# A change to a kernel

A Trainium2 kernel in Tile for eight cores. Each change is traced through the code before it is run; then its result is given, and at the end why.

## The inputs

From the reference program:

~~~python
kernel_name = 'mk_audio_tower_d1_tok_audfeat256_r4_b3420e'
~~~

The reference program's inputs, by name, type and shape, before any split over the cores:

~~~text
x: bfloat16 [64, 256, 128]
L0_tok_filt: bfloat16 [8, 128]
L0_tok_W_k: bfloat16 [1024, 64]
L0_tok_b_k: bfloat16 [64]
L0_attn_x_mix: bfloat16 [6, 64]
L0_attn_W_r: bfloat16 [64, 64]
L0_attn_W_k: bfloat16 [64, 64]
L0_attn_W_v: bfloat16 [64, 64]
L0_attn_W_o: bfloat16 [64, 64]
L0_attn_A_w: bfloat16 [64, 64]
L0_attn_B_w: bfloat16 [64, 64]
L0_attn_b_w: bfloat16 [64]
L0_attn_A_a: bfloat16 [64, 64]
L0_attn_B_a: bfloat16 [64, 64]
L0_attn_b_a: bfloat16 [64]
L0_attn_A_g: bfloat16 [64, 128]
L0_attn_B_g: bfloat16 [128, 64]
L0_attn_k_k: bfloat16 [64]
L0_attn_k_a: bfloat16 [64]
L0_attn_r_k: bfloat16 [64]
L0_attn_gn_w: bfloat16 [64]
L0_attn_gn_b: bfloat16 [64]
L0_ffn_gamma: bfloat16 [64]
L0_ffn_beta: bfloat16 [64]
L0_ffn_Wr: bfloat16 [64, 8]
L0_ffn_br: bfloat16 [8]
L0_ffn_W1: bfloat16 [8, 64, 128]
L0_ffn_b1: bfloat16 [8, 128]
L0_ffn_W2: bfloat16 [8, 128, 64]
L0_ffn_b2: bfloat16 [8, 64]
~~~

## The kernel

This version passes the check below. Parts that the changes do not touch are left out, as marked.

~~~python
import numpy as np
import ml_dtypes
import concourse.bass as bass
from concourse import mybir
F32 = mybir.dt.float32
F16 = mybir.dt.float16
BF16 = mybir.dt.bfloat16
I32 = mybir.dt.int32
U16 = mybir.dt.uint16
ACT = mybir.ActivationFunctionType
OP = mybir.AluOpType
DECAY_SCALE = -0.6065306597126334
KSH = 56.0 * float(np.log(2.0))
NLEV = 7
def _bc(ap, dim, n):
    shape = list(ap.shape)
    shape[dim] = n
    return ap.broadcast_to(shape)
def input_shard_spec():
    return {"x": (("core_a", "core_b", "hbm"), None, None)}
def _consts():
    i = np.arange(128)
    ident = np.eye(128)
    half = (i[:, None] // 64) == (i[None, :] // 64)
    cblk = np.eye(128) - half / 64.0
    tri = (i[:, None] <= i[None, :]) * 1.0
# ... lines 27 to 32 left out
    cdup = np.tile(c64, (2, 2))
    idup = np.tile(np.eye(64), (2, 2))
    d8 = (i[:, None] // 8 == np.arange(8)[None, :]) * 1.0
    pack = np.concatenate([ident, cblk, tri, ones, blk, cdup, idup, avg2, d8], axis=1).astype(np.float16)
    strict = (i[:, None] < i[None, :]) * 1
    incl = (i[:, None] <= i[None, :]) * 1
    maskA = np.concatenate([strict, incl, strict, incl], axis=1).astype(np.uint16)
    lev = []
    for n in range(NLEV):
        s = 1 << n
        j = np.array([c for c in range(128) if (c // s) % 2 == 0])
        m = ((i[:, None] // (2 * s)) == (j[None, :] // (2 * s))) & ((i[:, None] // s) % 2 == 1)
        lev.append(m.astype(np.uint16))
    masks = np.concatenate([maskA] + lev, axis=1)
    return pack, masks
def kernel(tc, ins, outs):
    nc = tc.nc
    out = outs[0]
    pack, masks = _consts()
    c_pack = nc.inline_tensor(pack, name="cpack")
    c_id = nc.inline_tensor(np.eye(128).astype(ml_dtypes.bfloat16), name="cid")
    c_mask = nc.inline_tensor(masks, name="cmask")
    A = lambda n: ins["L0_attn_" + n]
    Fn = lambda n: ins["L0_ffn_" + n]
    x = ins["x"]
    SHARE = {"he0": ("big", 2), "he1": ("big", 2)}
    for a, b in (("og", "t1"), ("sqo", "sqk"), ("sqh", "sqk"), ("h2s", "asb"), ("yg", "tw"), ("repa", "rep"),
                 ("repo", "rep"), ("reph", "rep"), ("gt6", "gt"), ("gt7", "gt"), ("svb", "gt"), ("sq", "sqk"), ("repk", "sgt")):
        SHARE[a] = (b, 1)
    for j in range(8):
        SHARE[f"zs{j // 4}{j % 4}"] = ("zs", 3)
    for j, a in enumerate(("Vt", "ksb", "kf", "gsb")):
        SHARE[f"zq{j}"] = (a, 1)
    with tc.sbuf_pool(name="const", bufs=1) as cp, tc.sbuf_pool(name="work", bufs=1) as work, tc.psum_pool(
        name="ps0", bufs=3
    ) as pp0, tc.psum_pool(name="ps1", bufs=3) as pp1, tc.psum_pool(name="ps2", bufs=2) as pp2:
        pools = [pp0, pp1, pp2]
        def psq(q, shape, dt=F32):
            return pools[q].tile(shape, dt, name=f"ps{q}", tag=f"ps{q}")
        def ctile(shape, dt, name):
            return cp.tile(shape, dt, name=name)
        xtok = [ctile([128, 2, 4, 128], BF16, f"xtok{q}") for q in range(2)]
        def xload(q, eng):
            for hh in range(2):
                eng.dma_start(
                    out=xtok[q][:, hh], in_=x[4 * hh + 2 * q : 4 * hh + 2 * q + 2, :, :].flatten().rearrange("(p f) -> p f", p=128)
                )
        identb = ctile([128, 128], BF16, "identb")
# ... lines 81 to 83 left out
        NBIG = 7
        ident, cblk, tri, ones128, blkc, cdup, idup = (cpk[:, 128 * k : 128 * k + 128] for k in range(NBIG))
# ... lines 86 to 91 left out
        mk = ctile([128, 512 + 64 * NLEV], U16, "mk")
# ... lines 93 to 109 left out
        NA = 9
# ... lines 111 to 117 left out
        VN = [A("b_a"), A("k_k"), A("k_a"), A("r_k"), A("gn_w"), A("gn_b"), Fn("gamma"), Fn("beta")]
        NV = len(VN)
# ... lines 120 to 122 left out
        V_BA, V_KK, V_KA, V_RK, V_GW, V_GB, V_GAM, V_BET = range(NV)
        bwrow = ctile([128, 128], BF16, "bwrow")
# ... lines 125 to 133 left out
        Asb = [work.tile([128, 4, 8, 128], F16, name=f"Asb{q}", tag=f"big_{q}", bufs=2) for q in range(2)]
        Esb = [[[ctile([128, 4, 128], F16, f"Esb{q}{hh}_{n}") for n in range(NLEV)] for hh in range(2)] for q in range(2)]
        XX = [[ctile([128, 1152], F16, f"XX{q}{hh}") for hh in range(2)] for q in range(2)]
        S0 = [ctile([128, 2, 128], BF16, f"S0{q}") for q in range(2)]
        E2 = [ctile([128, 4, 130], BF16, f"E2{q}") for q in range(2)]
        hs = [ctile([128, 2, 258], F16, f"hs{q}") for q in range(2)]
        hcp = [ctile([128, 512], F16, f"hcp{q}") for q in range(2)]
        xnb = [ctile([128, 512], F16, f"xn{q}") for q in range(2)]
        ygs_ = [ctile([128, 512], F16, f"ygs{q}") for q in range(2)]
        c2 = lambda t: t[:, 0:496].rearrange("p (a b) -> p a b", a=2)
        ysb = [[ctile([128, 4, 64], BF16, f"ysb{q}{hh}") for hh in range(2)] for q in range(2)]
        wbd = ctile([128, 2, 8, 128], F16, "wbd")
        bd = ctile([128, 5, 128], F16, "bd")
        kc = ctile([128, 2], F32, "kc")
        nc.vector.memset(xT[0][:, :, 512:520], 0.0)
        nc.vector.memset(xT[1][:, :, 512:520], 0.0)
        nc.vector.memset(kc[:, 0:1], KSH)
        nc.vector.memset(kc[:, 1:2], -KSH)
        for q in range(2):
            nc.vector.memset(hs[q][:, :, 0:1], 0.0)
        act0 = ctile([128, 1], F32, "act0")
        nc.scalar.activation(act0[:], kc[:, 0:1], ACT.Tanh)
        nc.vector.memset(wbd[:], 0.0)
        nc.vector.memset(bd[:], 0.0)
        id8 = work.tile([128, 512], F16, name="id8", tag="ygb_1", bufs=1)
        v8 = lambda t: t.rearrange("p (k i) -> p k i", i=128)
        def fill(q, hh):
            eng = nc.vector if q == 0 else nc.gpsimd
            if hh == 0 and q == 0:
                nc.vector.tensor_copy(v8(id8[:]), _bc(identb[:].unsqueeze(1), 1, 4))
            for w in range(2):
                eng.tensor_copy(XX[q][hh][:, 512 * w : 512 * w + 512], id8[:])
            if q == 1:
                for m in range(1, 4):
                    nc.gpsimd.memset(Asb[1][:, m, 4 * hh : 4 * hh + 4], 0.0)
            for n in range(NLEV):
                eng.tensor_copy(Esb[q][hh][n][:], v8(id8[:]))
        filtT = ctile([128, 8], BF16, "filtT")
        wc = ctile([128, 8, 64], F16, "wc")
        def xtrans(q):
            for hh in range(2):
                tp = psq(q, [128, 4, 128], BF16)
                for j in range(4):
                    nc.tensor.transpose(tp[:, j], xtok[q][:, hh, j], identb[:])
                dst = xT[q][:, hh, 0:512].rearrange("d (p j) -> d j p", j=4)
                if hh == 0:
                    nc.vector.tensor_copy(dst, tp[:])
                else:
                    nc.scalar.copy(dst, tp[:])
        def wtq(q, shape, dt, name):
            tag, n = SHARE.get(name, (name, 1))
            return work.tile(shape, dt, name=f"{name}_{q}", tag=f"{tag}_{q}", bufs=n)
        reps = {}
        def rs_stats(q, sq, nm):
            st = psq(q, [128, 4, 2])
            for c in range(4):
                nc.tensor.matmul(st[:, c], lhsT=sq[:, 128 * c : 128 * c + 128], rhs=avg2[:], start=True, stop=True)
            return st
        def rs_steps(q, st, scale, eps, op, nm, wide=False):
            xx = wtq(q, [128, 8], F32, "nx" + nm)
            yy = wtq(q, [128, 8], F32, "ny" + nm)
            tt = wtq(q, [128, 8], F32, "nt" + nm)
            uu = wtq(q, [128, 8], F32, "nu" + nm)
            rep = wtq(q, [128, 4, 2, 64], F32 if wide else F16, "rep" + nm)
            reps[q, nm] = rep
            bb = lambda t: _bc(t[:].unsqueeze(2), 2, 64)
            V = nc.vector
            return [
                lambda: V.tensor_scalar(xx[:], st[:].rearrange("p a b -> p (a b)"), scale, eps, OP.mult, op),
                lambda: V.tensor_scalar(yy[:].bitcast(I32), xx[:].bitcast(I32), -0.5, 1597463007.0, OP.mult, OP.add),
                lambda: V.tensor_mul(tt[:], yy[:], yy[:]),
                lambda: V.tensor_mul(tt[:], tt[:], xx[:]),
                lambda: V.tensor_scalar(uu[:], tt[:], 0.375, -1.25, OP.mult, OP.add),
                lambda: V.tensor_mul(uu[:], uu[:], tt[:]),
                lambda: V.scalar_tensor_tensor(
                    rep[:].rearrange("p a b c -> p (a b) c"), bb(uu), 1.875, bb(yy), OP.add, OP.mult
                ),
            ]
        def rs_bcast(q, nm, wide=False):
            rep = reps[q, nm]
            bc = psq(q, [128, 512])
            for c in range(4):
                nc.tensor.matmul(
                    bc[:, 128 * c : 128 * c + 128], lhsT=rep[:, c].rearrange("p a b -> p (a b)"),
                    rhs=ident32[:] if wide else ident, start=True, stop=True,
                )
            return bc
        avg2 = ctile([128, 2], BF16, "avg2")
        vec8 = ctile([128, NA], F32, "vec8")
        h_ = [work.tile([128, 512], F16, name=f"h_{q}", tag=f"h_{q}", bufs=1) for q in range(2)]
        aaT = ctile([64, 64], BF16, "aaT")
        vcab = ctile([64, 2, 64], F16, "vcab")
        rm = ctile([64, 2], F32, "rm")
        wm = ctile([64, 2, 8, 64], F16, "wm")
        vec = ctile([128, NV], F32, "vec")
        nkk = ctile([128, 4], F32, "nkk")
        col = lambda k: vec[:, k : k + 1]
        bsf = ctile([64, 5, 64], F16, "bsf")
        rkbd = ctile([128, 128], F16, "rkbd")
        ident32 = ctile([128, 128], F32, "ident32")
        def conv_mm(q, hp, lo, hi):
            for k in range(lo, hi):
                hh, f = divmod(k, 8)
                nc.tensor.matmul(
                    hp[64 * hh : 64 * hh + 64], lhsT=wc[:, f], rhs=xT[q][:, hh, f : f + 512],
                    start=(f == 0), stop=(f == 7),
                )
        def relu(q, hp):
            nc.scalar.activation(h_[q][:], hp[:], ACT.Relu, bias=vec8[:, 8:9])
            nc.gpsimd.tensor_copy(c2(hcp[q]), h_[q][:].rearrange("p (a b) -> p a b", a=2)[:, :, 0:248])
        def center(q):
            hc = psq(q, [128, 512])
            nc.tensor.matmul(hc[:], lhsT=cblk, rhs=h_[q][:], start=True, stop=True)
            sq = wtq(q, [128, 512], BF16, "sq")
            nc.scalar.activation(sq[:], hc[:], ACT.Square)
            return sq
        def hsmul(q, bc):
            nc.vector.tensor_tensor(
                out=hs[q][:, :, 1:257], in0=h_[q][:].rearrange("p (a b) -> p a b", a=2),
                in1=bc[:].rearrange("p (a b) -> p a b", a=2), op=OP.mult,
            )
        def wmul(lo, hi, src):
            nc.vector.tensor_tensor(
                out=wm[:, 1, lo:hi], in0=src, in1=_bc(vec8[0:64, lo:hi].unsqueeze(2), 2, 64), op=OP.mult
            )
            nc.vector.tensor_sub(wm[:, 0, lo:hi], src, wm[:, 1, lo:hi])
        def wprod(d):
            wps = psq(2, [128, 8, 64])
            nc.tensor.matmul(
                wps[:].rearrange("p a b -> p (a b)"), lhsT=cdup[0:64], rhs=wm[:, d].rearrange("p a b -> p (a b)"),
                start=True, stop=True,
            )
            return wps
        def wstore(d, wps):
            nc.vector.tensor_copy(wbd[0:64, d, :, 0:64], wps[0:64])
            nc.scalar.copy(wbd[64:128, d, :, 64:128], wps[64:128])
        ET = mybir.EngineType
        with tc.manual_schedule(engines={ET.PE, ET.Activation, ET.DVE}):
            xtrans(0)
            fps = psq(1, [128, 8], BF16)
            nc.tensor.transpose(fps[:], filt[:], identb[0:8, 0:8])
            nc.vector.tensor_copy(filtT[:], fps[:])
            xtrans(1)
            nc.vector.tensor_tensor(out=wc[:], in0=wk[:], in1=_bc(filtT[:].unsqueeze(2), 2, 64), op=OP.mult)
            hp0 = psq(0, [128, 512])
            conv_mm(0, hp0, 0, 16)
            vps8 = psq(2, [128, NA], BF16)
            nc.tensor.transpose(vps8[:], vrowa[:], identb[0:NA, 0:NA])
            nc.vector.tensor_copy(vec8[:], vps8[:])
            relu(0, hp0)
            aps = psq(2, [64, 64], BF16)
            nc.tensor.transpose(aps[:], aat[:], identb[0:64, 0:64])
            nc.scalar.copy(aaT[:], aps[:])
            nc.vector.tensor_copy(avg2[:], avg2f)
            nc.vector.reduce_sum(rm[:, 0:1], wall[:, 3], axis=mybir.AxisListType.X)
            nc.vector.tensor_scalar(rm[:, 0:1], rm[:, 0:1], -1.0 / 64, None, OP.mult)
            nc.vector.tensor_scalar(vcab[:, 0], wall[:, 3], rm[:, 0:1], None, OP.add)
            wmul(0, 4, wall[:, 0:4])
            hp1 = psq(1, [128, 512])
            conv_mm(1, hp1, 0, 3)
            sq0 = center(0)
            abps = psq(2, [64, 64])
            nc.tensor.matmul(abps[:], lhsT=aaT[:], rhs=ba[:], start=True, stop=True)
            nc.scalar.copy(vcab[:, 1], abps[:])
            conv_mm(1, hp1, 3, 7)
            st0 = rs_stats(0, sq0, "a")
            stp = rs_steps(0, st0, 1.0, 1e-5, OP.add, "a")
            wmul(6, 8, wall[:, 6:8])
            wmul(4, 6, vcab[:])
            for f in stp:
                f()
            w0 = wprod(0)
            w1_ = wprod(1)
            conv_mm(1, hp1, 7, 11)
            bc0 = rs_bcast(0, "a")
            wstore(0, w0)
            hsmul(0, bc0)
            wstore(1, w1_)
            conv_mm(1, hp1, 11, 16)
            relu(1, hp1)
            vps = psq(2, [128, NV], BF16)
            nc.tensor.transpose(vps[:], vrow[:], identb[0:NV, 0:NV])
            nc.vector.tensor_copy(vec[:], vps[:])
            nc.vector.tensor_scalar(nkk[:, 0:1], col(V_KK), -1.0, None, OP.mult)
            nc.vector.tensor_scalar(nkk[:, 1:2], col(V_KA), -0.5, 1.0, OP.mult, OP.add)
            nc.vector.tensor_scalar(nkk[:, 2:3], col(V_KA), 0.5, None, OP.mult)
            nc.vector.tensor_scalar(nkk[:, 3:4], col(V_BA), 0.5, None, OP.mult)
            nc.vector.reduce_sum(rm[:, 1:2], bsrc[:, 3], axis=mybir.AxisListType.X)
            nc.vector.tensor_scalar(rm[:, 1:2], rm[:, 1:2], -1.0 / 64, None, OP.mult)
            nc.vector.tensor_copy(bsf[:, 0:4], bsrc[:, 0:4])
            nc.vector.tensor_scalar(bsf[:, 4], bsrc[:, 3], rm[:, 1:2], None, OP.add)
            bps_ = psq(2, [128, 5, 64])
            nc.tensor.matmul(
                bps_[:].rearrange("p a b -> p (a b)"), lhsT=idup[0:64], rhs=bsf[:].rearrange("p a b -> p (a b)"),
                start=True, stop=True,
            )
            nc.vector.tensor_copy(bd[0:64, :, 0:64], bps_[0:64])
            nc.scalar.copy(bd[64:128, :, 64:128], bps_[64:128])
            nc.vector.tensor_copy(ident32[:], ident)
        nc.gpsimd.tensor_scalar(rkbd[:], blkc, col(V_RK), 0.0, OP.mult, OP.add)
        def ln1(q):
            sq = center(q)
            st = rs_stats(q, sq, "a")
            for f in rs_steps(q, st, 1.0, 1e-5, OP.add, "a"):
                f()
            hsmul(q, rs_bcast(q, "a"))
        for q in range(2):
            nc.gpsimd.memset(Asb[q][:, 0], 0.0)
            nc.gpsimd.memset(S0[q][:], 0.0)
            nc.gpsimd.memset(E2[q][:, :, 0:1], 2.0**56)
        for m in range(1, 4):
            nc.gpsimd.memset(Asb[0][:, m], 0.0)
        for hh in range(2):
            sl = slice(64 * hh, 64 * hh + 64)
            nc.gpsimd.dma_start(out=w1[sl], in_=Fn("W1")[:, :, :].rearrange("e d h -> d e h"))
            nc.gpsimd.dma_start(out=wr[sl], in_=Fn("Wr")[:, :])
            nc.gpsimd.memset(w1bd[64 - 64 * hh : 128 - 64 * hh, hh], 0.0)
        nc.gpsimd.dma_start(out=w2[:], in_=Fn("W2")[:, :, :].rearrange("e h d -> h e d"))
        nc.gpsimd.dma_start(out=b1r[:], in_=Fn("b1")[:, :])
        nc.gpsimd.dma_start(out=brb[:], in_=_bc(Fn("br")[:].unsqueeze(0), 0, 128))
        nc.gpsimd.dma_start(out=b2r[:], in_=_bc(Fn("b2")[:, :].unsqueeze(0), 0, 8))
        for q in range(2):
            for t in (hcp[q], xnb[q], ygs_[q]):
                nc.gpsimd.memset(t[:, 496:512], 0.0)
        ffn = []
        def ffn_prep():
            for hh in range(2):
                sl = slice(64 * hh, 64 * hh + 64)
                nc.gpsimd.tensor_scalar(w1bd[sl, hh], w1[sl], vec[sl, V_GAM : V_GAM + 1], 0.0, OP.mult, OP.add)
            betb = ctile([128, 1], BF16, "betb")
            nc.vector.tensor_copy(betb[:], col(V_BET))
            bps = psq(2, [128, 8])
            for e in range(8):
                nc.tensor.matmul(bps[:, e : e + 1], lhsT=w1[0:64, e], rhs=betb[0:64], start=True, stop=True)
            b1ps = psq(2, [128, 8], BF16)
            nc.tensor.transpose(b1ps[:], b1r[:], identb[0:8, 0:8])
            b1s = ctile([128, 8], F32, "b1s")
            nc.vector.tensor_copy(b1s[:], b1ps[:])
            b1c = ctile([128, 8], F32, "b1c")
            nc.vector.tensor_tensor(out=b1c[:], in0=bps[:], in1=b1s[:], op=OP.add)
            betf = ctile([64, 128], BF16, "betf")
            nc.vector.tensor_copy(betf[:], _bc(betb[0:64], 1, 128))
            rps = psq(2, [128, 8])
            nc.tensor.matmul(rps[:], lhsT=betf[:], rhs=wr[0:64], start=True, stop=True)
            brc = ctile([128, 8], F32, "brc")
            nc.vector.tensor_tensor(out=brc[:], in0=rps[:], in1=brb[:], op=OP.add)
            wrbd = ctile([128, 2, 8], F16, "wrbd")
            nc.gpsimd.memset(wrbd[:], 0.0)
            for hh in range(2):
                sl = slice(64 * hh, 64 * hh + 64)
                nc.gpsimd.tensor_scalar(wrbd[sl, hh], wr[sl], vec[sl, V_GAM : V_GAM + 1], 0.0, OP.mult, OP.add)
            b2p = ctile([64, 8, 64], F16, "b2p")
            nc.gpsimd.tensor_tensor(
                out=b2p[:], in0=_bc(b2r[:].unsqueeze(1), 1, 8), in1=_bc(d8.unsqueeze(2), 2, 64), op=OP.mult
            )
            ffn.append((b1c, brc, wrbd, b2p))
        def stream(q):
            def ps(shape, dt=F32):
                return psq(q, shape, dt)
            def wt(shape, dt, name):
                tag, n = SHARE.get(name, (name, 1))
                return work.tile(shape, dt, name=f"{name}_{q}", tag=f"{tag}_{q}", bufs=n)
            def rsqrt_bc(sq, scale, eps, op, nm, wide=False):
                f = rs_stats(q, sq, nm)
                for step in rs_steps(q, f, scale, eps, op, nm, wide):
                    step()
                return rs_bcast(q, nm, wide)
            h = h_[q]
            def proj(k, pq=q):
                pr = psq(pq, [128, 2, 256])
                nc.tensor.matmul(pr[:], lhsT=wbd[:, 0, k], rhs=hs[q][:, :, 1:257], start=True, stop=False)
                nc.tensor.matmul(pr[:], lhsT=wbd[:, 1, k], rhs=hs[q][:, :, 0:256], start=False, stop=True)
                return pr[:].rearrange("p a b -> p (a b)")
            pw = proj(1)
            tw = wt([128, 512], F16, "tw")
            nc.scalar.activation(tw[:], pw, ACT.Tanh)
            pk = proj(2)
            ksb = wt([128, 512], F16, "ksb")
            nc.scalar.copy(ksb[:], pk)
            sqk = wt([128, 512], BF16, "sqk")
            nc.scalar.activation(sqk[:], pk, ACT.Square, scale=col(V_KK))
            p2 = ps([128, 4, 128])
            for c in range(4):
                nc.tensor.matmul(p2[:, c], lhsT=tw[:, 128 * c : 128 * c + 128], rhs=bd[:, 0], start=True, stop=False)
                nc.tensor.matmul(p2[:, c], lhsT=ones128, rhs=bwrow[:], start=False, stop=True)
            sgt = wt([128, 4, 128], F32, "sgt")
            nc.scalar.activation(sgt[:], p2[:], ACT.Tanh, scale=0.5)
            sg = wt([128, 4, 128], F16, "sg")
            nc.vector.tensor_scalar(sg[:], sgt[:], 0.5, 0.5, OP.mult, OP.add)
            cum = ps([128, 4, 128])
            for c in range(4):
                nc.tensor.matmul(cum[:, c], lhsT=sg[:, c], rhs=tri, start=True, stop=True)
            E3 = wt([128, 512], BF16, "E3")
            nc.scalar.activation(E2[q][:, :, 1:129], cum[:], ACT.Exp, bias=kc[:, 0:1], scale=DECAY_SCALE)
            nc.scalar.activation(
                E3[:], cum[:].rearrange("p a b -> p (a b)"), ACT.Exp, bias=kc[:, 1:2], scale=-DECAY_SCALE
            )
            yield
            pa = proj(5)
            ath = wt([128, 512], F16, "ath")
            nc.scalar.activation(ath[:], pa, ACT.Tanh, bias=nkk[:, 3:4], scale=0.5)
            bck = rsqrt_bc(sqk, 64.0, 1e-24, OP.max, "k", wide=True)
            kkn = wt([128, 512], F16, "kkn")
            nc.vector.scalar_tensor_tensor(kkn[:], ksb[:], nkk[:, 0:1], bck[:], OP.mult, OP.mult)
            asb = wt([128, 512], F16, "asb")
            nc.vector.tensor_scalar(asb[:], ath[:], -0.5, -0.5, OP.mult, OP.add)
            t1 = wt([128, 512], F16, "t1")
            nc.vector.tensor_scalar(t1[:], ath[:], nkk[:, 2:3], nkk[:, 1:2], OP.mult, OP.add)
            aab = wt([128, 512], F16, "aab")
            nc.vector.tensor_mul(aab[:], kkn[:], asb[:])
            kf = wt([128, 512], F16, "kf")
            nc.vector.tensor_mul(kf[:], ksb[:], t1[:])
            bt = wt([128, 512], BF16, "bt")
            kt = wt([128, 512], BF16, "kt")
            ar = wt([128, 4, 2, 128], BF16, "ar")
            v4 = lambda t: t.rearrange("p (a b) -> p a b", a=4)
            nc.vector.tensor_mul(bt[:], aab[:], E3[:])
            nc.vector.tensor_mul(ar[:, :, 0], v4(kkn[:]), E2[q][:, :, 0:128])
            nc.vector.tensor_mul(kt[:], kf[:], E3[:])
            pr = proj(0)
            nc.vector.tensor_mul(ar[:, :, 1], v4(pr), E2[q][:, :, 1:129])
            def pairs(m, hh, pq):
                sl = slice(64 * hh, 64 * hh + 64)
                am = psq(pq, [128, 4, 128])
                src = bt if m < 2 else kt
                for c in range(2):
                    for p in range(2):
                        cg = 2 * p + c
                        nc.tensor.matmul(
                            am[:, 2 * c + p], lhsT=src[sl, 128 * cg : 128 * cg + 128], rhs=ar[sl, cg, m % 2],
                            start=True, stop=True,
                        )
                msk = _bc(mk[:, 128 * m : 128 * m + 128].unsqueeze(1), 1, 4)
                nc.vector.copy_predicated(Asb[q][:, m, 4 * hh : 4 * hh + 4], msk, am[:])
            pairs(0, 0, q)
            pairs(0, 1, q)
            rk = wt([128, 512], F16, "rk")
            nc.vector.tensor_mul(rk[:], pr, kf[:])
            yield
            side = sidework(q, proj, (rk, bt, kt), pairs)
            aux = {}
            def level(n, hh):
                s = 1 << n
                X = XX[q][hh]
                hv = lambda t, two: t.rearrange("p (a two s) -> p a two s", two=2, s=s)[:, :, two]
                pe = ps([128, 256])
                xh = hv(X[:, 0:512], 0)
                ns = 64 // s
                for b in range(4):
                    nc.tensor.matmul(
                        pe[:, 64 * b : 64 * b + 64], lhsT=Asb[q][:, 0, 4 * hh + b], rhs=xh[:, ns * b : ns * b + ns],
                        start=True, stop=True,
                    )
                E = Esb[q][hh][n][:].rearrange("p k i -> p (k i)")
                msk = _bc(mk[:, 512 + 64 * n : 576 + 64 * n].unsqueeze(1), 1, 4)
                eh = hv(E, 0)
                e4 = Esb[q][hh][n][:].rearrange("p k (a two s) -> p k a two s", two=2, s=s)[:, :, :, 0]
                nc.vector.copy_predicated(
                    e4, msk.rearrange("p k (a s) -> p k a s", s=s), pe[:].rearrange("p (k a s) -> p k a s", k=4, s=s)
                )
                last = n == NLEV - 1
                pxt = ps([128, 2, 256])
                xth = hv(X[:, 512:1024], 1)
                if not last:
                    for b in range(4):
                        nc.tensor.matmul(
                            pxt[:, 0, 64 * b : 64 * b + 64], lhsT=X[:, 512 + 128 * b : 640 + 128 * b],
                            rhs=eh[:, ns * b : ns * b + ns], start=True, stop=True,
                        )
                for b in range(4):
                    nc.tensor.matmul(
                        pxt[:, 1, 64 * b : 64 * b + 64], lhsT=E[:, 128 * b : 128 * b + 128],
                        rhs=xth[:, ns * b : ns * b + ns], start=True, stop=True,
                    )
                if last:
                    nc.scalar.copy(xth, pxt[:, 1].rearrange("p (a s) -> p a s", s=s))
                else:
                    w = X[:, 0 : 2 * (512 + s)].rearrange("p (w z) -> p w z", w=2)[:, :, 0:512]
                    w = w.rearrange("p w (a two s) -> p w a two s", two=2, s=s)[:, :, :, 0]
                    nc.scalar.copy(w, pxt[:].rearrange("p w (a s) -> p w a s", s=s))
# ... lines 514 to 595 left out
            def tok(ap, j):
                return ap.rearrange("k (t j) -> k t j", j=4)[:, :, j]
            NT = 128
            heb = {}
            ypb = {}
            def z1(hh, es):
                if hh not in heb:
                    heb[hh] = wt([128, 8, 512], BF16, f"he{hh}")
                sl = slice(64 * hh, 64 * hh + 64)
                for e in es:
                    zp = ps([128, 512])
                    nc.tensor.matmul(zp[:], lhsT=w1bd[:, hh, e], rhs=xnf, start=True, stop=True)
                    nc.scalar.activation(heb[hh][:, e], zp[:], ACT.Gelu, bias=b1c[:, e : e + 1])
# ... lines 609 to 686 left out
            def zexp(e):
                for j in range(4):
                    nc.tensor.matmul(
                        zq[j][:, e], lhsT=tok(heb[1][:, e], j), rhs=w2[:, e], start=True, stop=True
                    )
# ... lines 692 to 702 left out
            zsq = [wt([NT, 8, 64], F16, f"zq{j}") for j in range(4)]
            def zmul(j, lo, hi):
                nc.vector.tensor_tensor(
                    out=zsq[j][:, lo:hi], in0=zq[j][:, lo:hi], in1=_bc(wf[:, 4 + j, lo:hi].unsqueeze(2), 2, 64),
                    op=OP.mult,
                )
# ... lines 709 to 727 left out
        def sidework(q, proj_, rk, pairs):
            def ps(shape, dt=F32):
                return psq(2, shape, dt)
            def wt(shape, dt, name):
                tag, n = SHARE.get(name, (name, 1))
                return work.tile(shape, dt, name=f"{name}_{q}", tag=f"{tag}_{q}", bufs=n)
            def proj(k):
                return proj_(k, 2)
            bt, kt = rk[1], rk[2]
# ... lines 737 to 789 left out
            ggw = wt([128, 512], F16, "ggw")
            nc.gpsimd.tensor_scalar(ggw[:], gsb[:], col(V_GW), 0.0, OP.mult, OP.add)
            yield {"ggw": ggw}
            pv = proj(3)
            vsb = wt([128, 512], F16, "vsb")
            nc.scalar.copy(vsb[:], pv)
            yield {}
            sps = ps([128, 512])
            nc.tensor.matmul(sps[:], lhsT=rkbd[:], rhs=rk[0][:], start=True, stop=True)
            sv = wt([128, 512], F16, "sv")
            nc.vector.tensor_mul(sv[:], sps[:], vsb[:])
            svb = wt([128, 512], F16, "svb")
            nc.gpsimd.tensor_scalar(svb[:], sv[:], 1.0, col(V_GB), OP.mult, OP.add)
            ygb = wt([128, 512], F16, "ygb")
            nc.gpsimd.tensor_mul(ygb[:], svb[:], gsb[:])
            yield {"ygb": ygb}
        live = [stream(0), stream(1)]
        def run(q, n):
            for _ in range(n):
                if next(live[q], None) is not None:
                    pass
        run(0,1)
        fill(0, 0)
        fill(0, 1)
        ln1(1)
        run(0, 2)
        ffn_prep()
        run(1, 2)
        fill(1, 0)
        fill(1, 1)
        run(0, 3)
        run(1, 2)
        run(0, 4)
        run(1, 4)
        run(0, 4)
        run(1, 7)
        run(0, 100)
        run(1, 100)
        every = [[ctile([128, 8, 256], BF16, f"every{q}{hh}") for hh in range(2)] for q in range(2)]
        ov = out[:, :, :].rearrange("(r g s) t c -> g r (s t c)", r=8, g=4).rearrange("g r (p f) -> g p r f", p=124)
        order = [(0, 0), (0, 1), (1, 0), (1, 1)]
        with tc.collective(
            replica_groups=[list(range(8))], shared_outs=[every[q][hh][:] for q, hh in order], sems=4
        ) as cc:
# ... lines 834 to 840 left out
        for k, (q, hh) in enumerate(order):
            eng = (nc.sync, nc.scalar)[k % 2]
            eng.dma_start(out=ov[2 * hh + q], in_=every[q][hh][0:124])
~~~

## The check

Each version is built for the chip and then run in the instruction-level simulator with its race detector on. The run must end, and the outputs must be finite and agree with the reference within bounds. A version can fail by a data race, a semaphore race, a deadlock, NaN or inf, wrong values, a read of memory that it has not written, or a refusal by the build. The simulator fills memory that was never written with NaN and refuses most reads of bytes that still belong to an earlier tile. Tile gives a tile its slot at its first write; tiles of one tag take their slots in the order in which the code first writes them, while other ready work may be reordered; a deadlock over slots is found when the kernel is built.

## Change 1, to the kernel above

~~~diff
--- before.py
+++ after.py
@@ -52,6 +52,7 @@
     c_pack = nc.inline_tensor(pack, name="cpack")
     c_id = nc.inline_tensor(np.eye(128).astype(ml_dtypes.bfloat16), name="cid")
     c_mask = nc.inline_tensor(masks, name="cmask")
+    c_fill = nc.inline_tensor(np.tile(np.eye(128), (1, 8)).astype(np.float16), name="cfill")
     A = lambda n: ins["L0_attn_" + n]
     Fn = lambda n: ins["L0_ffn_" + n]
     x = ins["x"]
@@ -145,6 +146,8 @@
         wbd = ctile([128, 2, 8, 128], F16, "wbd")
         bd = ctile([128, 5, 128], F16, "bd")
         kc = ctile([128, 2], F32, "kc")
+        dum = work.tile([128, 512], F16, name="dum", tag="ygb_1", bufs=1)
+        nc.vector.memset(dum[:], 0.0)
         nc.vector.memset(xT[0][:, :, 512:520], 0.0)
         nc.vector.memset(xT[1][:, :, 512:520], 0.0)
         nc.vector.memset(kc[:, 0:1], KSH)
@@ -155,31 +158,30 @@
         nc.scalar.activation(act0[:], kc[:, 0:1], ACT.Tanh)
         nc.vector.memset(wbd[:], 0.0)
         nc.vector.memset(bd[:], 0.0)
-        id8 = work.tile([128, 512], F16, name="id8", tag="ygb_1", bufs=1)
-        v8 = lambda t: t.rearrange("p (k i) -> p k i", i=128)
-        def fill(q, hh):
-            eng = nc.vector if q == 0 else nc.gpsimd
-            if hh == 0 and q == 0:
-                nc.vector.tensor_copy(v8(id8[:]), _bc(identb[:].unsqueeze(1), 1, 4))
-            for w in range(2):
-                eng.tensor_copy(XX[q][hh][:, 512 * w : 512 * w + 512], id8[:])
-            if q == 1:
-                for m in range(1, 4):
-                    nc.gpsimd.memset(Asb[1][:, m, 4 * hh : 4 * hh + 4], 0.0)
-            for n in range(NLEV):
-                eng.tensor_copy(Esb[q][hh][n][:], v8(id8[:]))
+        def fill(q, n):
+            for hh in range(2):
+                if n < 0:
+                    nc.sync.dma_start(out=XX[q][hh][:, 0:1024], in_=c_fill[:, :])
+                else:
+                    nc.sync.dma_start(out=Esb[q][hh][n][:], in_=c_fill[:, 0:512].rearrange("p (k i) -> p k i", k=4))
+        def warm(n):
+            wp = psq(2, [128, 512])
+            for _ in range(n):
+                nc.tensor.matmul(wp[:], lhsT=dum[:, 0:128], rhs=dum[:], start=True, stop=True)
         filtT = ctile([128, 8], BF16, "filtT")
         wc = ctile([128, 8, 64], F16, "wc")
         def xtrans(q):
+            tps = []
             for hh in range(2):
                 tp = psq(q, [128, 4, 128], BF16)
                 for j in range(4):
                     nc.tensor.transpose(tp[:, j], xtok[q][:, hh, j], identb[:])
+                tps.append(tp)
+            return tps
+        def xcopy(q, tps, engs):
+            for hh in range(2):
                 dst = xT[q][:, hh, 0:512].rearrange("d (p j) -> d j p", j=4)
-                if hh == 0:
-                    nc.vector.tensor_copy(dst, tp[:])
-                else:
-                    nc.scalar.copy(dst, tp[:])
+                (nc.vector.tensor_copy if engs[hh] == "v" else nc.scalar.copy)(dst, tps[hh][:])
         def wtq(q, shape, dt, name):
             tag, n = SHARE.get(name, (name, 1))
             return work.tile(shape, dt, name=f"{name}_{q}", tag=f"{tag}_{q}", bufs=n)
@@ -233,7 +235,7 @@
         ident32 = ctile([128, 128], F32, "ident32")
         def conv_mm(q, hp, lo, hi):
             for k in range(lo, hi):
-                hh, f = divmod(k, 8)
+                f, hh = divmod(k, 2)
                 nc.tensor.matmul(
                     hp[64 * hh : 64 * hh + 64], lhsT=wc[:, f], rhs=xT[q][:, hh, f : f + 512],
                     start=(f == 0), stop=(f == 7),
@@ -265,16 +267,115 @@
             )
             return wps
         def wstore(d, wps):
-            nc.vector.tensor_copy(wbd[0:64, d, :, 0:64], wps[0:64])
+            nc.scalar.copy(wbd[0:64, d, :, 0:64], wps[0:64])
             nc.scalar.copy(wbd[64:128, d, :, 64:128], wps[64:128])
+        P = [{}, {}]
+        def proj_q(q, k, pq):
+            pr = psq(pq, [128, 2, 256])
+            nc.tensor.matmul(pr[:], lhsT=wbd[:, 0, k], rhs=hs[q][:, :, 1:257], start=True, stop=False)
+            nc.tensor.matmul(pr[:], lhsT=wbd[:, 1, k], rhs=hs[q][:, :, 0:256], start=False, stop=True)
+            return pr[:].rearrange("p a b -> p (a b)")
+        def pairs_q(q, m, hh, pq):
+            sl = slice(64 * hh, 64 * hh + 64)
+            am = psq(pq, [128, 4, 128])
+            src = P[q]["bt"] if m < 2 else P[q]["kt"]
+            ar = P[q]["ar"]
+            for c in range(2):
+                for p in range(2):
+                    cg = 2 * p + c
+                    nc.tensor.matmul(
+                        am[:, 2 * c + p], lhsT=src[sl, 128 * cg : 128 * cg + 128], rhs=ar[sl, cg, m % 2],
+                        start=True, stop=True,
+                    )
+            msk = _bc(mk[:, 128 * m : 128 * m + 128].unsqueeze(1), 1, 4)
+            nc.vector.copy_predicated(Asb[q][:, m, 4 * hh : 4 * hh + 4], msk, am[:])
+        v4 = lambda t: t.rearrange("p (a b) -> p a b", a=4)
+        def s_w(q):
+            pw = proj_q(q, 1, q)
+            tw = P[q]["tw"] = wtq(q, [128, 512], F16, "tw")
+            nc.scalar.activation(tw[:], pw, ACT.Tanh)
+        def s_k(q):
+            pk = proj_q(q, 2, q)
+            sqk = P[q]["sqk"] = wtq(q, [128, 512], BF16, "sqk")
+            nc.scalar.activation(sqk[:], pk, ACT.Square, scale=col(V_KK))
+            ksb = P[q]["ksb"] = wtq(q, [128, 512], F16, "ksb")
+            nc.scalar.copy(ksb[:], pk)
+        def s_p2(q):
+            tw = P[q]["tw"]
+            p2 = psq(q, [128, 4, 128])
+            for c in range(4):
+                nc.tensor.matmul(p2[:, c], lhsT=tw[:, 128 * c : 128 * c + 128], rhs=bd[:, 0], start=True, stop=False)
+                nc.tensor.matmul(p2[:, c], lhsT=ones128, rhs=bwrow[:], start=False, stop=True)
+            sgt = P[q]["sgt"] = wtq(q, [128, 4, 128], F32, "sgt")
+            nc.scalar.activation(sgt[:], p2[:], ACT.Tanh, scale=0.5)
+        def s_sg(q):
+            sg = P[q]["sg"] = wtq(q, [128, 4, 128], F16, "sg")
+            nc.vector.tensor_scalar(sg[:], P[q]["sgt"][:], 0.5, 0.5, OP.mult, OP.add)
+            cum = P[q]["cum"] = psq(q, [128, 4, 128])
+            for c in range(4):
+                nc.tensor.matmul(cum[:, c], lhsT=sg[:, c], rhs=tri, start=True, stop=True)
+        def s_exp(q):
+            cum = P[q]["cum"]
+            E3 = P[q]["E3"] = wtq(q, [128, 512], BF16, "E3")
+            nc.scalar.activation(
+                E3[:], cum[:].rearrange("p a b -> p (a b)"), ACT.Exp, bias=kc[:, 1:2], scale=-DECAY_SCALE
+            )
+            nc.scalar.activation(E2[q][:, :, 1:129], cum[:], ACT.Exp, bias=kc[:, 0:1], scale=DECAY_SCALE)
+        def s_a(q):
+            pa = proj_q(q, 5, q)
+            ath = wtq(q, [128, 512], F16, "ath")
+            nc.scalar.activation(ath[:], pa, ACT.Tanh, bias=nkk[:, 3:4], scale=0.5)
+            asb = P[q]["asb"] = wtq(q, [128, 512], F16, "asb")
+            nc.gpsimd.tensor_scalar(asb[:], ath[:], -0.5, -0.5, OP.mult, OP.add)
+            t1 = P[q]["t1"] = wtq(q, [128, 512], F16, "t1")
+            nc.gpsimd.tensor_scalar(t1[:], ath[:], nkk[:, 2:3], nkk[:, 1:2], OP.mult, OP.add)
+        def s_st(q):
+            st = rs_stats(q, P[q]["sqk"], "k")
+            P[q]["nk"] = rs_steps(q, st, 64.0, 1e-24, OP.max, "k", wide=True)
+        def s_nk(q, lo, hi):
+            for f in P[q]["nk"][lo:hi]:
+                f()
+        def s_bck(q):
+            P[q]["bck"] = rs_bcast(q, "k", True)
+        def s_kf(q):
+            kf = P[q]["kf"] = wtq(q, [128, 512], F16, "kf")
+            nc.vector.tensor_mul(kf[:], P[q]["ksb"][:], P[q]["t1"][:])
+        def s_kkn(q):
+            D = P[q]
+            kkn = D["kkn"] = wtq(q, [128, 512], F16, "kkn")
+            nc.vector.scalar_tensor_tensor(kkn[:], D["ksb"][:], nkk[:, 0:1], D["bck"][:], OP.mult, OP.mult)
+            aab = wtq(q, [128, 512], F16, "aab")
+            nc.vector.tensor_mul(aab[:], kkn[:], D["asb"][:])
+            bt = D["bt"] = wtq(q, [128, 512], BF16, "bt")
+            nc.vector.tensor_mul(bt[:], aab[:], D["E3"][:])
+            ar = D["ar"] = wtq(q, [128, 4, 2, 128], BF16, "ar")
+            nc.vector.tensor_mul(ar[:, :, 0], v4(kkn[:]), E2[q][:, :, 0:128])
+        def s_pr(q):
+            P[q]["pr"] = proj_q(q, 0, q)
+        def s_kt(q):
+            kt = P[q]["kt"] = wtq(q, [128, 512], BF16, "kt")
+            nc.vector.tensor_mul(kt[:], P[q]["kf"][:], P[q]["E3"][:])
+        def s_ar1(q):
+            D = P[q]
+            nc.vector.tensor_mul(D["ar"][:, :, 1], v4(D["pr"]), E2[q][:, :, 1:129])
+            rk = D["rk"] = wtq(q, [128, 512], F16, "rk")
+            nc.vector.tensor_mul(rk[:], D["pr"], D["kf"][:])
+        for q in range(2):
+            nc.gpsimd.memset(Asb[q][:, 0].bitcast(F32), 0.0)
+            nc.gpsimd.memset(S0[q][:], 0.0)
+            nc.gpsimd.memset(E2[q][:, :, 0:1], 2.0**56)
         ET = mybir.EngineType
         with tc.manual_schedule(engines={ET.PE, ET.Activation, ET.DVE}):
-            xtrans(0)
+            warm(5)
+            tp0 = xtrans(0)
             fps = psq(1, [128, 8], BF16)
             nc.tensor.transpose(fps[:], filt[:], identb[0:8, 0:8])
             nc.vector.tensor_copy(filtT[:], fps[:])
-            xtrans(1)
+            xcopy(0, tp0, "vs")
+            tp1 = xtrans(1)
             nc.vector.tensor_tensor(out=wc[:], in0=wk[:], in1=_bc(filtT[:].unsqueeze(2), 2, 64), op=OP.mult)
+            xcopy(1, tp1, "vs")
+            warm(4)
             hp0 = psq(0, [128, 512])
             conv_mm(0, hp0, 0, 16)
             vps8 = psq(2, [128, NA], BF16)
@@ -283,34 +384,37 @@
             relu(0, hp0)
             aps = psq(2, [64, 64], BF16)
             nc.tensor.transpose(aps[:], aat[:], identb[0:64, 0:64])
-            nc.scalar.copy(aaT[:], aps[:])
+            nc.vector.tensor_copy(aaT[:], aps[:])
+            hp1 = psq(1, [128, 512])
+            conv_mm(1, hp1, 0, 4)
             nc.vector.tensor_copy(avg2[:], avg2f)
+            nc.vector.tensor_copy(ident32[:], ident)
             nc.vector.reduce_sum(rm[:, 0:1], wall[:, 3], axis=mybir.AxisListType.X)
             nc.vector.tensor_scalar(rm[:, 0:1], rm[:, 0:1], -1.0 / 64, None, OP.mult)
             nc.vector.tensor_scalar(vcab[:, 0], wall[:, 3], rm[:, 0:1], None, OP.add)
             wmul(0, 4, wall[:, 0:4])
-            hp1 = psq(1, [128, 512])
-            conv_mm(1, hp1, 0, 3)
             sq0 = center(0)
             abps = psq(2, [64, 64])
             nc.tensor.matmul(abps[:], lhsT=aaT[:], rhs=ba[:], start=True, stop=True)
-            nc.scalar.copy(vcab[:, 1], abps[:])
-            conv_mm(1, hp1, 3, 7)
+            nc.vector.tensor_copy(vcab[:, 1], abps[:])
+            conv_mm(1, hp1, 4, 10)
             st0 = rs_stats(0, sq0, "a")
             stp = rs_steps(0, st0, 1.0, 1e-5, OP.add, "a")
             wmul(6, 8, wall[:, 6:8])
             wmul(4, 6, vcab[:])
+            w0 = wprod(0)
+            w1_ = wprod(1)
+            conv_mm(1, hp1, 10, 16)
+            relu(1, hp1)
+            wstore(0, w0)
             for f in stp:
                 f()
-            w0 = wprod(0)
-            w1_ = wprod(1)
-            conv_mm(1, hp1, 7, 11)
             bc0 = rs_bcast(0, "a")
-            wstore(0, w0)
+            wstore(1, w1_)
+            sq1 = center(1)
+            st1 = rs_stats(1, sq1, "a")
+            stp1 = rs_steps(1, st1, 1.0, 1e-5, OP.add, "a")
             hsmul(0, bc0)
-            wstore(1, w1_)
-            conv_mm(1, hp1, 11, 16)
-            relu(1, hp1)
             vps = psq(2, [128, NV], BF16)
             nc.tensor.transpose(vps[:], vrow[:], identb[0:NV, 0:NV])
             nc.vector.tensor_copy(vec[:], vps[:])
@@ -327,22 +431,54 @@
                 bps_[:].rearrange("p a b -> p (a b)"), lhsT=idup[0:64], rhs=bsf[:].rearrange("p a b -> p (a b)"),
                 start=True, stop=True,
             )
+            s_w(0)
             nc.vector.tensor_copy(bd[0:64, :, 0:64], bps_[0:64])
             nc.scalar.copy(bd[64:128, :, 64:128], bps_[64:128])
-            nc.vector.tensor_copy(ident32[:], ident)
+            s_k(0)
+            for f in stp1:
+                f()
+            bc1 = rs_bcast(1, "a")
+            s_p2(0)
+            s_st(0)
+            hsmul(1, bc1)
+            s_nk(0, 0, 6)
+            s_a(0)
+            s_sg(0)
+            s_w(1)
+            s_nk(0, 6, 7)
+            s_exp(0)
+            s_bck(0)
+            s_k(1)
+            s_p2(1)
+            s_kf(0)
+            s_kkn(0)
+            s_st(1)
+            s_pr(0)
+            s_a(1)
+            s_nk(1, 0, 2)
+            s_sg(1)
+            s_nk(1, 2, 6)
+            pairs_q(0, 0, 0, 0)
+            pairs_q(0, 0, 1, 0)
+            s_nk(1, 6, 7)
+            s_exp(1)
+            s_bck(1)
+            s_kt(0)
+            s_ar1(0)
+            s_kf(1)
+            s_kkn(1)
+            s_pr(1)
+            pairs_q(1, 0, 0, 1)
+            pairs_q(1, 0, 1, 1)
+            s_kt(1)
+            s_ar1(1)
         nc.gpsimd.tensor_scalar(rkbd[:], blkc, col(V_RK), 0.0, OP.mult, OP.add)
-        def ln1(q):
-            sq = center(q)
-            st = rs_stats(q, sq, "a")
-            for f in rs_steps(q, st, 1.0, 1e-5, OP.add, "a"):
-                f()
-            hsmul(q, rs_bcast(q, "a"))
+        for n in range(-1, NLEV):
+            for q in range(2):
+                fill(q, n)
         for q in range(2):
-            nc.gpsimd.memset(Asb[q][:, 0], 0.0)
-            nc.gpsimd.memset(S0[q][:], 0.0)
-            nc.gpsimd.memset(E2[q][:, :, 0:1], 2.0**56)
-        for m in range(1, 4):
-            nc.gpsimd.memset(Asb[0][:, m], 0.0)
+            for m in range(1, 4):
+                nc.gpsimd.memset(Asb[q][:, m].bitcast(F32), 0.0)
         for hh in range(2):
             sl = slice(64 * hh, 64 * hh + 64)
             nc.gpsimd.dma_start(out=w1[sl], in_=Fn("W1")[:, :, :].rearrange("e d h -> d e h"))
@@ -399,77 +535,11 @@
                     step()
                 return rs_bcast(q, nm, wide)
             h = h_[q]
-            def proj(k, pq=q):
-                pr = psq(pq, [128, 2, 256])
-                nc.tensor.matmul(pr[:], lhsT=wbd[:, 0, k], rhs=hs[q][:, :, 1:257], start=True, stop=False)
-                nc.tensor.matmul(pr[:], lhsT=wbd[:, 1, k], rhs=hs[q][:, :, 0:256], start=False, stop=True)
-                return pr[:].rearrange("p a b -> p (a b)")
-            pw = proj(1)
-            tw = wt([128, 512], F16, "tw")
-            nc.scalar.activation(tw[:], pw, ACT.Tanh)
-            pk = proj(2)
-            ksb = wt([128, 512], F16, "ksb")
-            nc.scalar.copy(ksb[:], pk)
-            sqk = wt([128, 512], BF16, "sqk")
-            nc.scalar.activation(sqk[:], pk, ACT.Square, scale=col(V_KK))
-            p2 = ps([128, 4, 128])
-            for c in range(4):
-                nc.tensor.matmul(p2[:, c], lhsT=tw[:, 128 * c : 128 * c + 128], rhs=bd[:, 0], start=True, stop=False)
-                nc.tensor.matmul(p2[:, c], lhsT=ones128, rhs=bwrow[:], start=False, stop=True)
-            sgt = wt([128, 4, 128], F32, "sgt")
-            nc.scalar.activation(sgt[:], p2[:], ACT.Tanh, scale=0.5)
-            sg = wt([128, 4, 128], F16, "sg")
-            nc.vector.tensor_scalar(sg[:], sgt[:], 0.5, 0.5, OP.mult, OP.add)
-            cum = ps([128, 4, 128])
-            for c in range(4):
-                nc.tensor.matmul(cum[:, c], lhsT=sg[:, c], rhs=tri, start=True, stop=True)
-            E3 = wt([128, 512], BF16, "E3")
-            nc.scalar.activation(E2[q][:, :, 1:129], cum[:], ACT.Exp, bias=kc[:, 0:1], scale=DECAY_SCALE)
-            nc.scalar.activation(
-                E3[:], cum[:].rearrange("p a b -> p (a b)"), ACT.Exp, bias=kc[:, 1:2], scale=-DECAY_SCALE
-            )
-            yield
-            pa = proj(5)
-            ath = wt([128, 512], F16, "ath")
-            nc.scalar.activation(ath[:], pa, ACT.Tanh, bias=nkk[:, 3:4], scale=0.5)
-            bck = rsqrt_bc(sqk, 64.0, 1e-24, OP.max, "k", wide=True)
-            kkn = wt([128, 512], F16, "kkn")
-            nc.vector.scalar_tensor_tensor(kkn[:], ksb[:], nkk[:, 0:1], bck[:], OP.mult, OP.mult)
-            asb = wt([128, 512], F16, "asb")
-            nc.vector.tensor_scalar(asb[:], ath[:], -0.5, -0.5, OP.mult, OP.add)
-            t1 = wt([128, 512], F16, "t1")
-            nc.vector.tensor_scalar(t1[:], ath[:], nkk[:, 2:3], nkk[:, 1:2], OP.mult, OP.add)
-            aab = wt([128, 512], F16, "aab")
-            nc.vector.tensor_mul(aab[:], kkn[:], asb[:])
-            kf = wt([128, 512], F16, "kf")
-            nc.vector.tensor_mul(kf[:], ksb[:], t1[:])
-            bt = wt([128, 512], BF16, "bt")
-            kt = wt([128, 512], BF16, "kt")
-            ar = wt([128, 4, 2, 128], BF16, "ar")
-            v4 = lambda t: t.rearrange("p (a b) -> p a b", a=4)
-            nc.vector.tensor_mul(bt[:], aab[:], E3[:])
-            nc.vector.tensor_mul(ar[:, :, 0], v4(kkn[:]), E2[q][:, :, 0:128])
-            nc.vector.tensor_mul(kt[:], kf[:], E3[:])
-            pr = proj(0)
-            nc.vector.tensor_mul(ar[:, :, 1], v4(pr), E2[q][:, :, 1:129])
+            proj = lambda k, pq=q: proj_q(q, k, pq)
+            ksb, kf, bt, kt, ar, pr = (P[q][n] for n in ("ksb", "kf", "bt", "kt", "ar", "pr"))
             def pairs(m, hh, pq):
-                sl = slice(64 * hh, 64 * hh + 64)
-                am = psq(pq, [128, 4, 128])
-                src = bt if m < 2 else kt
-                for c in range(2):
-                    for p in range(2):
-                        cg = 2 * p + c
-                        nc.tensor.matmul(
-                            am[:, 2 * c + p], lhsT=src[sl, 128 * cg : 128 * cg + 128], rhs=ar[sl, cg, m % 2],
-                            start=True, stop=True,
-                        )
-                msk = _bc(mk[:, 128 * m : 128 * m + 128].unsqueeze(1), 1, 4)
-                nc.vector.copy_predicated(Asb[q][:, m, 4 * hh : 4 * hh + 4], msk, am[:])
-            pairs(0, 0, q)
-            pairs(0, 1, q)
-            rk = wt([128, 512], F16, "rk")
-            nc.vector.tensor_mul(rk[:], pr, kf[:])
-            yield
+                pairs_q(q, m, hh, pq)
+            rk = P[q]["rk"]
             side = sidework(q, proj, (rk, bt, kt), pairs)
             aux = {}
             def level(n, hh):
@@ -808,23 +878,13 @@
             for _ in range(n):
                 if next(live[q], None) is not None:
                     pass
-        run(0,1)
-        fill(0, 0)
-        fill(0, 1)
-        ln1(1)
-        run(0, 2)
+        run(0,4)
         ffn_prep()
-        run(1, 2)
-        fill(1, 0)
-        fill(1, 1)
-        run(0, 3)
-        run(1, 2)
-        run(0, 4)
-        run(1, 4)
-        run(0, 4)
-        run(1, 7)
-        run(0, 100)
-        run(1, 100)
+        run(1,4)
+        run(0,4)
+        run(1,7)
+        run(0,100)
+        run(1,100)
         every = [[ctile([128, 8, 256], BF16, f"every{q}{hh}") for hh in range(2)] for q in range(2)]
         ov = out[:, :, :].rearrange("(r g s) t c -> g r (s t c)", r=8, g=4).rearrange("g r (p f) -> g p r f", p=124)
         order = [(0, 0), (0, 1), (1, 0), (1, 1)]
~~~

### Trace

1. Hunks, in order.
 - `c_fill`: a float16 DRAM constant, [128, 1024], the 128-identity repeated eight times.
 - `dum`: replaces `id8` in tag `ygb_1` and is zeroed by DVE.
 - `fill(q, n)`: now sync DMAs into `XX[q][hh][:, 0:1024]` and `Esb[q][hh][n]`. `warm(n)` writes a `ps2` tile.
 - `xtrans` is split into transposes and `xcopy`.
 - `conv_mm` alternates hh. `wstore` is all ACT.
 - `s_*`, `proj_q`, `pairs_q`: the stream's head moves into the manual schedule, with results kept in `P[q]`.
 - `Asb[q][:, 0]`, `S0`, `E2` memsets move ahead of the block; m = 1..3 stay after it. Asb is cleared through a float32 view.
 - `asb` and `t1` move to GpSimd. `ln1` goes.
 - The stream loses two yields, and the `run` order changes.

2. `dum` and `warm`. `nc.vector.memset(dum[:], 0.0)` writes all 512 columns before `warm(5)` reads `dum[:, 0:128]` and `dum[:]`. Tag `ygb_1` is next first written by `ygb` of stream 1, after `warm(4)`. The output is 512 fp32, one bank, and every matmul has `start=True`. Nothing reads `wp`, so its slot frees after its last matmul. Harmless.

3. Does `conv_mm` break accumulation by keeping two groups open in one bank? k=0 gives f=0, hh=0, starting on partitions 0-63; k=1 starts on 64-127; k=2 is f=1, hh=0 without start; k=14 and 15 stop. The Trainium skill's PSUM page says first_mm clears bits for the bank times the quadrants written, and that groups in different quadrants of one bank are independent. The halves are quadrants 0-1 and 2-3. Both use all 128 rows, so they differ in column tile only, not row tile. The pieces 0-4, 4-10 and 10-16 cover all sixteen. The sums hold.

4. PSUM slots in the manual block, `ps0` (3): tp0 takes two and hp0 the third. Then hc, st0, bc0, pw, pk, p2, st, pa, cum and bck each have a reader issued soon after. The tight place is `s_pr(0)`, whose tile lives until `s_ar1(0)`: the two `pairs_q(0, 0, …)` tiles come between, so pr + am + am = 3. bck was consumed by `s_kkn(0)` before `s_pr(0)`, and cum by `s_exp(0)`. Three of three, with each release earlier in code than the next request.

5. `ps1` (3): fps, tp1, tp1 is three; hp1 then reuses fps. hp1 stays open until `relu(1)`, with no other `ps1` request in between. hc, st1, bc1 follow. For stream 1, st is read by `s_nk(1, 0, 2)` ahead of `s_sg(1)`'s cum, and cum by `s_exp(1)` ahead of `s_bck(1)`. The end repeats pr + two am. Fits.

6. `ps2` (2): wp, wp, vps8, aps, abps are each done before the second next. w0 and w1_ occupy both; vps needs w0 freed by `wstore(0, w0)`, and bps_ needs w1_ freed by `wstore(1, w1_)`. Both stand earlier. No cycle.

7. Is there a slot deadlock in `sgt`? `"repk"` maps to `("sgt", 1)`, so `rep` of the k statistics and `sgt` share one slot. Only step 6 of `rs_steps` writes `rep`. For q=0 the order is `s_p2(0)` (writes sgt), `s_nk(0, 0, 6)`, `s_sg(0)` (reads sgt), `s_nk(0, 6, 7)` (writes rep). For q=1: `s_p2(1)`, `s_nk(1, 0, 2)`, `s_sg(1)`, `s_nk(1, 2, 6)`, `s_nk(1, 6, 7)`. The split after six steps exists exactly for this. Had all seven run ahead of `s_sg`, DVE would have waited on its own later instruction; it does not.

8. `sqk`: `sq` shares it with bufs 1. sq0 is last read by st0's matmuls, and `s_k(0)` writes sqk later; sq1 is read by st1 before `s_k(1)`. The other head tags (`tw`, `ksb`, `kf`, `asb`, `t1`) have their partners in the tail of the same stream.

9. Reads before writes in the head. `s_w(0)` needs `wbd` (memset plus both `wstore`s, done) and `hs[0]` (`hsmul(0, bc0)`, column 0 memset). `s_k` needs `vec`, copied from vps before. `s_p2(0)` needs `bd`, both copies of which stand after `s_w(0)` but before `s_p2(0)`. `s_bck` needs `ident32`, now copied beside `avg2`. `s_kkn` reads `E2[q][:, :, 0:128]`: column 0 comes from the moved memset, the rest from `s_exp`. `pairs_q` merges into `Asb[q][:, 0]`, whose memset moved ahead of the block. `s_w(1)` follows `hsmul(1, bc1)`. `s_kf` needs `t1` from `s_a`. All are written first.

10. Would the late `Asb[q][:, m]` memsets for m = 1..3 wipe results? The head uses m = 0 only; the other m are reached from `sidework`, entered by `run`, after the memsets in code. The view halves 128 halves to 64 floats, contiguous, starting at multiples of 2048 bytes. Zero has the same bits. Step 1's moved clear also covers all eight blocks of m = 0.

11. GpSimd operands: `asb` and `t1` read `ath` in SBUF and write SBUF; the scalars are immediates or float32 `nkk` columns. No PSUM. The consumers on DVE get Tile's semaphores.

12. DMA fill: n = -1 copies [128, 1024] onto [128, 1024]; n = 0..6 copies [128, 4, 128] onto the same shape. dtypes are equal, so sync is legal. Columns 0:512 and 512:1024 of XX each get four identities, as `id8` gave. All stand before `run(0,4)`, so `level` waits on them.

13. Stream names: `ksb, kf, bt, kt, ar, pr` and `rk` come from `P`; `v4` is now in the enclosing function, and `h`, `wt`, `ps`, `rsqrt_bc` stay. Lines 514-595, 609-686, 692-702 and 709-727 are left out, so a use of a dropped local such as `kkn` cannot be excluded.

14. `run` order. With two yields gone, `run(0,4)` reaches the former sixth yield before `ffn_prep()`; formerly three. Could `ffn` be read while empty? The printed uses of `b1c` are in `z1`, beside the feed-forward stage, after the seven levels; the unpacking line is left out. `ffn_prep` holds bps and b1ps together, both `ps2` slots. The printed yields of `sidework` hold no PSUM tile, since pv is copied to `vsb` first; the rest of it is partly left out. Nothing printed makes this a failure.

15. Weighing. No printed line produces a fault. The riskiest new access is `rep` in the `sgt` slot, closed by `s_nk(0, 0, 6)` / `s_sg(0)` / `s_nk(0, 6, 7)`; next is the interleaved `conv_mm`, closed by the separate quadrants. What remains is the changed interleaving against unseen lines. The forecast is a pass.

Verdict before the run: it passes the check (chance of passing: 80 in 100).

### Result

The version passed the check.

## Why change 1 passed

A near version read memory that it had not written, or went out of bounds:

~~~text
concourse.bass_interp.WorkerFailure: Worker process crashed during simulation: 1 (exit code 1), 2 (exit code 1), 3 (exit code 1), 4 (exit code 1), 5 (exit code 1), 6 (exit code 1), 7 (exit code 1), 8 (exit code 1)
Worker 1 raised RuntimeError: Attempt to read data for sbuf tensor E20_200 (id: 65) accessed memory that's partially uninitialized
(The other workers' errors are in this exception's `raised`, and on stderr.)
~~~

From that version to this one:

~~~diff
--- before.py
+++ after.py
@@ -361,4 +361,8 @@
             rk = D["rk"] = wtq(q, [128, 512], F16, "rk")
             nc.vector.tensor_mul(rk[:], D["pr"], D["kf"][:])
+        for q in range(2):
+            nc.gpsimd.memset(Asb[q][:, 0].bitcast(F32), 0.0)
+            nc.gpsimd.memset(S0[q][:], 0.0)
+            nc.gpsimd.memset(E2[q][:, :, 0:1], 2.0**56)
         ET = mybir.EngineType
         with tc.manual_schedule(engines={ET.PE, ET.Activation, ET.DVE}):
@@ -473,8 +477,4 @@
             for q in range(2):
                 fill(q, n)
-        for q in range(2):
-            nc.gpsimd.memset(Asb[q][:, 0].bitcast(F32), 0.0)
-            nc.gpsimd.memset(S0[q][:], 0.0)
-            nc.gpsimd.memset(E2[q][:, :, 0:1], 2.0**56)
         for q in range(2):
             for m in range(1, 4):
~~~

The place most likely to break is the hoisted head's use of state that GpSimd clears. `s_kkn` reads `E2[q][:, :, 0:128]`; `s_exp` writes only `E2[q][:, :, 1:129]`, so column 0 comes solely from `nc.gpsimd.memset(E2[q][:, :, 0:1], 2.0**56)`. That memset now stands before the manual block, so Tile, which draws dependencies from the accesses as the code writes them, makes the read wait for it.

In the near version the same three memsets stood after the block. `s_kkn(0)` then had no earlier writer of column 0, and the simulator stopped on `E20_200`, "partially uninitialized": tile `E20`, with columns 1 to 128 written. The message names the tensor but not the instruction; `s_kkn(0)` is likely, being the first read of column 0 in the printed code.

The old kernel also had these memsets after its manual block, but the reads sat inside `stream`, first entered by `run` still later. Moving the head forward removed that protection.

`Asb[q][:, 0]` had the same fault: `pairs_q` merges into it inside the block, and a later clear would have erased the merged blocks (not run). The rule, that a tile's bytes are written earlier in code than they are read, comes from the code and the message.

On a chip. No chip run of this version is shown, and a pass in the simulator leaves that open.

The trace in hindsight. Step 9 decided it: "column 0 comes from the moved memset, the rest from `s_exp`", with the `Asb[q][:, 0]` clear beside it. That is the line the near version lacks at this place. Step 15 ranked the `sgt` slot as the riskiest access instead; step 7's account of that slot recounts correctly, but the near run failed on `E2`. Steps 13 and 14 rested partly on left-out lines; the pass settles for the simulator that no dropped local is used, that `ffn` is filled in time and that the PSUM slots suffice.

To carry over. When work is hoisted into an earlier block, check for every tile it reads or merges into that the initialising memsets, including single edge columns written by no other instruction, now precede it in the code.
